# A change to a kernel

A Trainium2 kernel in raw Bass. Each change is traced through the code before it is run; then its result is given, and at the end why.

## The inputs

The reference program's inputs, by name, type and shape:

~~~text
x: float32 [16, 128, 256]
ctx_2048: float32 [16, 128, 256]
L0_attn_Wq: float32 [256, 256]
L0_attn_bq: float32 [256]
L0_attn_Wk: float32 [64, 256]
L0_attn_bk: float32 [64]
L0_attn_Wv: float32 [64, 256]
L0_attn_bv: float32 [64]
L0_attn_Wo: float32 [256, 256]
L0_attn_bo: float32 [256]
L0_attn_q_gain: float32 [16]
L0_xattn_time_decay: float32 [256]
L0_xattn_time_first: float32 [256]
L0_ffn_up_weight: float32 [1024, 256]
L0_ffn_down_weight: float32 [256, 1024]
L0_ffn_up_scale: float32 [1024]
L0_ffn_down_scale: float32 [256]
L0_ffn_output_scale: float32 [1]
~~~

## The kernel

This version passes the check below. Parts that the changes do not touch are left out, as marked.

~~~python
from contextlib import ExitStack
import numpy as np
import concourse.bass as bass
from concourse import mybir
ALU = mybir.AluOpType
ACT = mybir.ActivationFunctionType
F32 = mybir.dt.float32
F16 = mybir.dt.float16
BF16 = mybir.dt.bfloat16
I32 = mybir.dt.int32
AX_X = mybir.AxisListType.X
B, S, D = 16, 128, 256
H, KVH = 16, 4
HD = D // H
KVD = KVH * HD
NQK = H + KVH
QK = NQK * HD
DFF = 1024
T = 2
PAIRS = B // T
NC = D // 128
NJ = DFF // 128
E = D + 2 * KVD
REP = H // KVH
VW = 32
QTR = 32
BR = 96
HB = REP + 1
BLOCKS = T * HB + T
SEG = S + 1
MASKED = -1e30
RMS_EPS = 1.1920929e-07
LN_EPS = 1e-5
GAIN_LIMIT = 16.0
U_MAX = 60.0
U_MIN = -50.0
K_UP = 20.0
def build(nc, x, xT, ctxT, wqkv, biases, gains, wo, decay_in, first_in, up, down, up_s, down_s, out_s,
          rope_cos, rope_sin, ident_in, out):
    with ExitStack() as ctx:
        def sb(name, shape, dt=F32):
            return ctx.enter_context(nc.sbuf_tensor(name, shape, dt))
        def sem(name):
            return ctx.enter_context(nc.semaphore(name))
        banks = ctx.enter_context(nc.psum_tensor("banks", [128, 8, 512], F32))
        HID_N = 2
        XT_N = 4
        X_N = 3
        CTX_N = 2
        V_N = 4
        SQ_N = 1
        RSC_N = 2
        ROPE_N = 1
        ROT_N = 2
        QN_N = 2
        STACK_N = 3
        ROWS_N = 3
        PROBS_N = 3
        ATT_N = 1
        R1_N = 2
        X1_N = 2
        MV_N = 2
        KE_N = 2
        Z_N = 2
        X2_N = 3
        R3_N = 2
        OUT_N = 2
# ... lines 68 to 123 left out
        row_max = sb("row_max", [128, T * KVH, REP])
        shift = sb("shift", [128, S])
        probs = sb("probs", [128, PROBS_N, KVH, REP, S])
        prec = sb("prec", [128, T, H])
        att_un = sb("att_un", [128, T, REP, S])
        att = sb("att", [128, ATT_N, T, H, HD])
        attT_sb = sb("attT_sb", [128, NC, T, 128])
        r1 = sb("r1", [128, R1_N, T, D])
        x1 = sb("x1", [128, X1_N, T, D])
        stats = [sb(f"stats{n}", [128, MV_N, T, 3]) for n in range(3)]
        veps = [sb(f"veps{n}", [128, MV_N, T]) for n in range(3)]
        rstd = [sb(f"rstd{n}", [128, MV_N, T]) for n in range(3)]
        offset = [sb(f"offset{n}", [128, MV_N, T]) for n in range(3)]
        ke = sb("ke", [128, KE_N, NC, 2, T, SEG])
        state = sb("state", [128, 2 * NC * T * SEG + 1])
        ratio = sb("ratio", [128, NC, 2, T, S])
        newt = sb("newt", [128, NC, T, S])
        rec0 = sb("rec0", [128, NC, T, S])
        ny = sb("ny", [128, NC, T, S])
        z = sb("z", [128, Z_N, T, D])
        x2 = sb("x2", [128, X2_N, T, D])
        x2hi = sb("x2hi", [128, NC, T, S], F16)
        x2lo = sb("x2lo", [128, NC, T, S], F16)
        hid = sb("hid", [128, HID_N, 2, T * S])
        hid_hi = sb("hid_hi", [128, NJ, T * S], F16)
        hid_lo = sb("hid_lo", [128, NJ, T * S], F16)
        r3 = sb("r3", [128, R3_N, T, D])
        outb = sb("outb", [128, OUT_N, T, D])
        up_f = sb("up_f", [128, NC, DFF])
        dn_f = sb("dn_f", [128, NJ, D])
        tables = probs[:, 0].rearrange("p g j s -> p (g j s)")
        masked_f = tables[:, 0:4 * REP * QTR].rearrange("p (u j q) -> p u j q", u=4, j=REP)
        maskq_f = tables[:, 1024:1024 + REP * S].rearrange("p (j s) -> p j s", j=REP)
        later_f = probs[:, 1]
        spare = probs[0:BR, 2].rearrange("p g j s -> p (g j s)")
        bias_in = spare[:, 0:E + D]
        bias_rest = spare[:, E + D:2 * (E + D)]
        names = dict(
            qkv_mm=1, scores_mm=8, pv_mm=8, un_tr=2, attT_tr=1, wo_mm=1, x1T_tr=1, ny_tr=1, x2T_tr=1, up_mm=4, dn_mm=4,
            rows_mm=8, rows_max=8, max_tr=1, shift_done=1,
            v_out=1, sq_done=1, ssum_done=1, ln_rms=1, y0_done=1, ysq_done=1, vy_done=1, ny0_done=1,
            rscale_done=1, cos_done=1, sin_done=2, rot_done=1, qn_done=1, hi_done=1, lo_done=1, stack_done=2,
            probs_done=4, un_out=2, prec_done=1, att_done=1, attT_out=1,
            r1_done=1, ag1=1, ve1=1, rs1=1, x1_done=2,
            ek_done=2, kv_done=1, scan_done=1, ratio_done=2, ln_done=1, rec0_done=1, newt_done=1, guess_done=1,
            ny_done=1, z_done=1, ag2=1, ve2=1, rs2=1, x2_done=2,
            x2hi_done=1, x2lo_done=1, hid_done=8, hi0_done=1, hi1_done=1, hi2_done=1, hi3_done=1,
            lo0_done=1, lo1_done=1, lo2_done=1, lo3_done=1,
            o3_done=1, r3_done=1, ag3=1, ve3=1, rs3=1, out_done=2, of1=2, of2=2, of3=2, msq_done=1, vy3_done=1)
        ON = dict(
            qn_done="GGVVGGGV",
            hi_done="AGGGGAGA",
            lo_done="VGVVGGGG",
            stack_done="AVAAAAAA",
            kv_done="VGVVGVGG",
            newt_done="GGGVGGVG",
            guess_done="VVVGGVGV",
            lo2_done="GGGVGGVV",
            r3_done="GGVGVVVV")
        PJ = (0, 2, 4, 0, 2, 0, 6, 2)
        SC = (((2, 6), (2, 4)), ((0, 4), (2, 4)), ((6, 4), (0, 4)), ((2, 4), (6, 4)),
              ((0, 4), (0, 4)), ((4, 2), (2, 4)), ((6, 4), (6, 2)), ((2, 0), (4, 6)))
        PV = ((6, 7), (2, 3), (0, 1), (6, 7), (0, 1), (2, 3), (2, 3), (0, 1))
        AC = (6, 2, 0, 7, 0, 0, 5, 6)
        WO = (6, 2, 1, 6, 4, 4, 3, 3)
        X1 = (3, 6, 6, 6, 4, 2, 6, 5)
        YT = (0, 7, 0, 5, 3, 5, 3, 5)
        X2 = (7, 5, 6, 2, 7, 3, 7, 0)
        DN = (1, 4, 5, 6, 0, 1, 4, 6)
        UP = ((7, 6, 1, 0), (6, 5, 4, 7), (6, 2, 3, 4), (2, 4, 3, 3),
              (7, 2, 0, 1), (4, 7, 5, 6), (4, 7, 5, 6), (7, 5, 1, 7))
        IN_SBUF = ((0, 0, 1, 0), (0, 0, 1, 0), (0, 0, 1, 0), (0, 0, 1, 0),
                   (0, 0, 1, 0), (0, 0, 1, 0), (0, 0, 1, 0), (0, 0, 1, 0))
        LAST_IN_PSUM = (0, 0, 0, 0, 0, 0, 0, 1)
        WHOLE = ()
        FIRST = 2
        first_bank = banks[:, FIRST:FIRST + 2].rearrange("p b f -> p (b f)").bitcast(F16)
        sems = {n: sem(n) for n in names if n not in ON}
        sems.update({n + on: sem(n + on) for n in ON for on in sorted(set(ON[n]))})
        slots = dict(xT_in=XT_N, x_in=X_N, ctx_in=CTX_N, rows_in=ROWS_N, stored=OUT_N)
        moved = {n: [sem(f"{n}{k}") for k in range(slots[n])] for n in slots}
        project_in = [sem(f"project_in{c}") for c in range(NC)]
        first_xT_in = [sem(f"first_xT_in{c}") for c in range(NC)]
        idle_ready = sem("idle_ready")
        ident_half = sem("ident_half")
        first_tr = sem("first_tr")
        first_out = sem("first_out")
        bias_in_done = sem("bias_in_done")
        bias_out_in = sem("bias_out_in")
        bias_out_ready = sem("bias_out_ready")
        gains_in = sem("gains_in")
        rope_in = sem("rope_in")
        params_in = sem("params_in")
        wo_in = sem("wo_in")
        up_in = sem("up_in")
        down_in = sem("down_in")
        ident_done = sem("ident_done")
        bias_ones = sem("bias_ones")
        bias_ready = sem("bias_ready")
        eps_ready = sem("eps_ready")
        value_ready = sem("value_ready")
        masks_made = sem("masks_made")
        masks_ready = sem("masks_ready")
        pads_ready = sem("pads_ready")
        guard_ready = sem("guard_ready")
        gain_ready = sem("gain_ready")
        small_ready = sem("small_ready")
        rates_ready = sem("rates_ready")
        now_ready = sem("now_ready")
        decay_ready = sem("decay_ready")
        up_ready = sem("up_ready")
        dn_signs = sem("dn_signs")
        dn_ready = sem("dn_ready")
        def signal(name, p):
            return sems[name + ON[name][p]] if name in ON else sems[name]
        def done(eng, name, p, k=None):
            k = names[name] if k is None else k
            before = ON[name][:p].count(ON[name][p]) if name in ON else p
            eng.wait_ge(signal(name, p), before * names[name] + k)
        def turn(name, p):
            return p - 1 if name in ("rows_in", "xT_in") else p
        def arrival(name, p):
            return moved[name][turn(name, p) % slots[name]]
        def landed(eng, name, p):
            eng.wait_ge(arrival(name, p), 16 * (turn(name, p) // slots[name] + 1))
        def hidden(p, n):
            if n in WHOLE:
                return hid[:, p % HID_N]
            if IN_SBUF[p][n]:
                return hid[:, sum(IN_SBUF[q][n] for q in range(p)) % HID_N]
            return banks[:, UP[p][n]].rearrange("p (j s) -> p j s", j=2)
        def down_of(j):
            return dn_f[:, j] if j // 2 in WHOLE else dn_sb[:, j]
        def scaled(p):
            return banks[:, DN[p]].rearrange("p (t d) -> p t d", t=T) if LAST_IN_PSUM[p] else r3[:, p % R3_N]
        def alone(eng):
            eng.nop(nofuse=True)
# ... lines 261 to 264 left out
        PARAMS = 16 * len(params)
        ROPE_IN = 16 * len(rope_loads)
        GAINS = 7
        WARM = 8
        SMALL = 6
        MASKS = 8
        GUARDS = 3
# ... lines 272 to 274 left out
            def load_xT(p):
                sp.dma_start(xT_sb[:, p % XT_N], xT[p]).then_inc(arrival("xT_in", p), 16)
            def load_x(p):
                sp.dma_start(x_sb[:, p % X_N], x[p]).then_inc(arrival("x_in", p), 16)
            def load_ctx(p):
                sp.dma_start(ctxT_sb[:, p % CTX_N], ctxT[p]).then_inc(arrival("ctx_in", p), 16)
            def head_rows(p):
                done(sp, "stack_done", p)
                sp.dma_start_transpose(rows[:, p % ROWS_N], stack[:, p % STACK_N].rearrange("p b g r d -> p (b g r d)"))\
                    .then_inc(arrival("rows_in", p), 16)
            def store(p):
                done(sp, "out_done", p)
                sp.dma_start(out[p], outb[:, p % OUT_N]).then_inc(arrival("stored", p), 16)
# ... lines 288 to 365 left out
            def first_rows():
                done(pe, "stack_done", 0)
                pe.wait_ge(ident_half, 1)
                for b in range(BLOCKS):
                    mm = nc.tensor.transpose(first_bank[:, b * 128:(b + 1) * 128],
                                             stack[:, 0, b].rearrange("p g r d -> p (g r d)"), id_h[:])
                mm.then_inc(first_tr, 1)
            def rows_there(p):
                if p == 0:
                    pe.wait_ge(first_out, 2)
                else:
                    landed(pe, "rows_in", p)
# ... lines 378 to 422 left out
            def products(p, t):
                done(pe, "probs_done", p, 2 * (t + 1))
                if t == 0:
                    done(pe, "v_out", p)
                    if p == 0:
                        pe.wait_ge(value_ready, 1)
                for g in range(KVH):
                    r = VW * g
                    nc.tensor.matmul(banks[r:r + VW, PV[p][t], :], v_sb[:, p % V_N, t, g, :],
                                     probs[:, (T * p + t) % PROBS_N, g].rearrange("p j s -> p (j s)"),
                                     start=True, stop=True).then_inc(sems["pv_mm"], 1)
            def attention_to_tokens(p, t):
                done(pe, "un_out", p, t + 1)
                if p == 0 and t == 0:
                    pe.wait_ge(ident_done, 16)
                for j in range(REP):
                    mm = nc.tensor.transpose(banks[:, PV[p][t], j * 128:(j + 1) * 128], att_un[:, t, j, :], id_f[:])
                mm.then_inc(sems["un_tr"], 1)
            def attention_to_channels(p):
                done(pe, "att_done", p)
                a = att[:, p % ATT_N].rearrange("p t h d -> p t (h d)")
                for c in range(NC):
                    for t in range(T):
                        mm = nc.tensor.transpose(banks[:, AC[p], (2 * c + t) * 128:(2 * c + t + 1) * 128],
                                                 a[:, t, c * 128:(c + 1) * 128], id_f[:])
                mm.then_inc(sems["attT_tr"], 1)
            def project_out(p):
                done(pe, "attT_out", p)
                if p == 0:
                    pe.wait_ge(wo_in, 16)
                    pe.wait_ge(bias_out_ready, 4)
                nc.tensor.matmul(banks[:, WO[p]], ones_b[:], bias_rows[:, E:E + D].unsqueeze(1).to_broadcast([BR, T, D]),
                                 start=True, stop=False)
                for t in range(T):
                    for c in range(NC):
                        mm = nc.tensor.matmul(banks[:, WO[p], t * D:(t + 1) * D], attT_sb[:, c, t, :], wo_sb[:, c, :],
                                              start=False, stop=(t == T - 1 and c == NC - 1))
                mm.then_inc(sems["wo_mm"], 1)
            def x1_to_channels(p):
                done(pe, "x1_done", p)
                for c in range(NC):
                    for t in range(T):
                        mm = nc.tensor.transpose(banks[:, X1[p], (2 * c + t) * 128:(2 * c + t + 1) * 128],
                                                 x1[:, p % X1_N, t, c * 128:(c + 1) * 128], id_f[:])
                mm.then_inc(sems["x1T_tr"], 1)
            def mixed_to_tokens(p):
                done(pe, "ny_done", p)
                for t in range(T):
                    for c in range(NC):
                        mm = nc.tensor.transpose(banks[:, YT[p], t * D + c * 128:t * D + (c + 1) * 128], ny[:, c, t, :],
                                                 id_f[:])
                mm.then_inc(sems["ny_tr"], 1)
            def x2_to_channels(p):
                done(pe, "x2_done", p)
                for c in range(NC):
                    for t in range(T):
                        mm = nc.tensor.transpose(banks[:, X2[p], (2 * c + t) * 128:(2 * c + t + 1) * 128],
                                                 x2[:, p % X2_N, t, c * 128:(c + 1) * 128], id_f[:])
                mm.then_inc(sems["x2T_tr"], 1)
# ... lines 482 to 782 left out
        def _(act):
# ... lines 784 to 789 left out
            def masks():
                act.wait_ge(masks_made, 2)
                for u in range(4):
                    r = QTR * u
                    nc.scalar.activation(masked[r:r + QTR], masked_f[r:r + QTR, u], ACT.Copy).then_inc(masks_ready, 1)
                    nc.scalar.activation(later[r:r + QTR], later_f[r:r + QTR, u], ACT.Copy).then_inc(masks_ready, 1)
            def decay_rates():
                act.wait_ge(params_in, PARAMS)
                nc.scalar.activation(tdec2[:], tdec[:], ACT.Exp).then_inc(rates_ready, 1)
                act.wait_ge(rates_ready, 1)
                nc.scalar.activation(tdec[:], tdec2[:], ACT.Exp, scale=-1.0).then_inc(rates_ready, 1)
            def now_gains():
                act.wait_ge(small_ready, SMALL)
                nc.scalar.activation(now_gain[:], u_clip[:], ACT.Exp).then_inc(now_ready, 1)
            def up_signs():
                act.wait_ge(up_in, 16)
                nc.scalar.activation(up_sb[:], up_f[:], ACT.Sign).then_inc(up_ready, 1)
            def down_signs():
                act.wait_ge(down_in, 16)
                nc.scalar.activation(dn_f[:], dn_f[:], ACT.Sign).then_inc(dn_signs, 1)
            def down_weights():
                act.wait_ge(dn_signs, 1)
                act.wait_ge(small_ready, SMALL)
                for j in range(NJ):
                    nc.scalar.activation(down_of(j), dn_f[:, j], ACT.Copy, scale=ups_pow[:, j:j + 1]).then_inc(dn_ready, 1)
            def squares(p):
                done(act, "qkv_mm", p)
                nc.scalar.activation(sq[:, p % SQ_N].rearrange("p (t h) d -> p t (h d)", t=T), banks[:, PJ[p]:PJ[p] + T, 0:QK],
                                     ACT.Square, scale=HD ** -0.5).then_inc(sems["sq_done"], 1)
            def take_values(p):
                done(act, "qkv_mm", p)
                nc.scalar.activation(v_sb[:, p % V_N, :, :, 0:HD],
                                     banks[:, PJ[p]:PJ[p] + T, QK:E].rearrange("p t (g d) -> p t g d", g=KVH),
                                     ACT.Copy).then_inc(sems["v_out"], 1)
            def mean_log(p):
                done(act, "ssum_done", p)
                if p == 0:
                    act.wait_ge(eps_ready, 3)
                nc.scalar.activation(lnms[:], ssum[:], ACT.Ln, bias=rms_eps[:, 0:1]).then_inc(sems["ln_rms"], 1)
            def first_root(p):
                done(act, "ln_rms", p)
                nc.scalar.activation(y0[:], lnms[:], ACT.Exp, scale=-0.5).then_inc(sems["y0_done"], 1)
            def high_heads(p):
                done(act, "qn_done", p)
                nc.scalar.activation(stack[:, p % STACK_N, 0:T * HB, :, 0, :].rearrange("p b g d -> p (b g) d"),
                                     qn[:, p % QN_N], ACT.Copy).then_inc(signal("hi_done", p), 1)
            def swap_keys(p):
                done(act, "lo_done", p)
                done(act, "hi_done", p)
                k = stack[:, p % STACK_N, 0:T * HB].rearrange("p (t b) g r d -> p t b g r d", t=T)[:, :, REP]
                for to, of in ((0, 1), (1, 0)):
                    nc.scalar.activation(stack[:, p % STACK_N, T * HB:BLOCKS, :, to, :], k[:, :, :, of, :], ACT.Copy)\
                        .then_inc(signal("stack_done", p), 1)
            def first_rows_out():
                act.wait_ge(first_tr, 1)
                half = 8
                nc.scalar.activation(rows[:, 0, 0:half].rearrange("p b s -> p (b s)"), first_bank[:, 0:half * 128], ACT.Copy)\
                    .then_inc(first_out, 1)
            def exps(p, t, h):
                done(act, "scores_mm", p, KVH * (t + 1))
                b = SC[p][t][h]
                nc.scalar.activation(probs[:, (T * p + t) % PROBS_N, 2 * h:2 * h + 2].rearrange("p n j s -> p n (j s)"),
                                     banks[:, b:b + 2], ACT.Exp).then_inc(sems["probs_done"], 1)
            def take_products(p, t):
                done(act, "pv_mm", p, KVH * (t + 1))
                nc.scalar.activation(att_un[:, t].rearrange("p j s -> p (j s)"), banks[:, PV[p][t]], ACT.Copy)\
                    .then_inc(sems["un_out"], 1)
            def take_channels(p):
                done(act, "attT_tr", p)
                nc.scalar.activation(attT_sb[:].rearrange("p c t s -> p (c t s)"), banks[:, AC[p]], ACT.Copy)\
                    .then_inc(sems["attT_out"], 1)
            def keys(p):
                done(act, "x1T_tr", p)
                if p == 0:
                    act.wait_ge(small_ready, SMALL)
                for c in range(NC):
                    nc.scalar.activation(ke[:, p % KE_N, c, 1, :, 0:S], banks[:, X1[p], c * T * S:(c + 1) * T * S]
                                         .rearrange("p (t s) -> p t s", t=T), ACT.Exp, bias=k_bias[:, c:c + 1])\
                        .then_inc(sems["ek_done"], 1)
            def log_den(p):
                done(act, "ratio_done", p)
                nc.scalar.activation(newt[:], ratio[:, :, 1], ACT.Ln).then_inc(sems["ln_done"], 1)
            def first_rec(p):
                done(act, "ln_done", p)
                nc.scalar.activation(rec0[:], newt[:], ACT.Exp, scale=-1.0).then_inc(sems["rec0_done"], 1)
            def high_x2(p):
                done(act, "x2T_tr", p)
                nc.scalar.activation(x2hi[:].rearrange("p c t s -> p (c t s)"), banks[:, X2[p]], ACT.Copy)\
                    .then_inc(sems["x2hi_done"], 1)
            def relu(p, n):
                done(act, "up_mm", p, n + 1)
                if p == 0 and n == 0:
                    act.wait_ge(small_ready, SMALL)
                for s in range(2):
                    j = 2 * n + s
                    nc.scalar.activation(hidden(p, n)[:, s], banks[:, UP[p][n], s * T * S:(s + 1) * T * S],
                                         ACT.Relu, scale=ups_man[:, j:j + 1]).then_inc(sems["hid_done"], 1)
            def high_bits(p, n):
                done(act, "hid_done", p, 2 * n + 2)
                nc.scalar.activation(hid_hi[:, 2 * n:2 * n + 2], hidden(p, n), ACT.Copy)\
                    .then_inc(signal(f"hi{n}_done", p), 1)
            def normed(n, p):
                done(act, f"rs{n + 1}", p)
                done(act, f"of{n + 1}", p)
                rows_of, to, name = ((r1[:, p % R1_N], x1[:, p % X1_N], "x1_done"), (z[:, p % Z_N], x2[:, p % X2_N], "x2_done"),
                                     (r3[:, p % R3_N], outb[:, p % OUT_N], "out_done"))[n]
                for t in range(T):
                    nc.scalar.activation(to[:, t], rows_of[:, t, :], ACT.Identity, bias=offset[n][:, p % MV_N, t:t + 1],
                                         scale=rstd[n][:, p % MV_N, t:t + 1]).then_inc(signal(name, p), 1)
            masks()
            squares(0)
# ... lines 901 to 1115 left out
            high_bits(6, 1)
            done(act, "r3_done", 4)
            normed(1, 7)
            done(act, "lo2_done", 5)
# ... lines 1120 to 1140 left out
        @block.gpsimd
        def _(pool):
            def small_tables():
                nc.gpsimd.memset(half_neg[:], -0.5).then_inc(eps_ready, 1)
                nc.gpsimd.memset(rms_eps[:], RMS_EPS).then_inc(eps_ready, 1)
                nc.gpsimd.memset(zero[:], 0.0).then_inc(eps_ready, 1)
            def value_ones():
                nc.gpsimd.memset(v_sb[:].rearrange("p n t g d -> p (n t g) d")[:, :, HD:VW], 1.0).then_inc(value_ready, 1)
            def mask_tables():
                pool.wait_ge(eps_ready, 3)
                nc.gpsimd.affine_select(out=tables[:, 0:512], in_=zero[:].to_broadcast([128, 512]),
                                        compare_op=ALU.is_ge, fill=pool.to_reg(MASKED),
                                        base=-1, pattern=[[QTR, 4], [0, REP], [1, QTR]], channel_multiplier=-1)\
                    .then_inc(masks_made, 1)
                nc.gpsimd.affine_select(out=later_f.rearrange("p u h s -> p (u h s)"), in_=zero[:].to_broadcast([128, 16 * S]),
                                        compare_op=ALU.is_ge, fill=pool.to_reg(1.0),
                                        base=0, pattern=[[-QTR, 4], [QTR, 4], [-1, S]], channel_multiplier=1)\
                    .then_inc(masks_made, 1)
            def scan_pads():
                nc.gpsimd.memset(ke[:].rearrange("p b c a t s -> p (b c a t) s")[:, :, S:SEG], 0.0).then_inc(pads_ready, 1)
                nc.gpsimd.memset(state[:, 0:1], 0.0).then_inc(pads_ready, 1)
                nc.gpsimd.memset(shift[:], 0.0).then_inc(pads_ready, 1)
            def half_identity():
                pool.wait_ge(ident_done, 16)
                nc.gpsimd.tensor_copy(id_h[:], id_f[:]).then_inc(ident_half, 1)
            def split_out_biases():
                pool.wait_ge(bias_out_in, 16)
                rows_of, rest, to = bias_in[:, E:E + D], bias_rest[:, E:E + D], bias_rows[:, E:E + D]
                nc.gpsimd.tensor_copy(to, rows_of).then_inc(bias_out_ready, 1)
                pool.wait_ge(bias_out_ready, 1)
                nc.gpsimd.tensor_tensor(rest, rows_of, to, ALU.subtract).then_inc(bias_out_ready, 1)
                pool.wait_ge(bias_out_ready, 2)
                nc.gpsimd.tensor_copy(to[0:64], rest[0:64]).then_inc(bias_out_ready, 1)
                pool.wait_ge(bias_out_ready, 3)
                nc.gpsimd.tensor_tensor(to[0:32], rest[0:32], to[0:32], ALU.subtract).then_inc(bias_out_ready, 1)
            def guard_tables():
                pool.wait_ge(pads_ready, 3)
                pool.wait_ge(ident_done, 16)
                nc.gpsimd.affine_select(out=maskq_f.rearrange("p j s -> p (j s)"), in_=zero[:].to_broadcast([128, REP * S]),
                                        compare_op=ALU.is_ge, fill=pool.to_reg(MASKED),
                                        base=0, pattern=[[0, REP], [-1, S]], channel_multiplier=1)\
                    .then_inc(guard_ready, 1)
                nc.gpsimd.tensor_copy(id_b[:], id_f[:]).then_inc(guard_ready, 1)
                pool.wait_ge(guard_ready, 2)
                nc.gpsimd.tensor_copy(maskq_sb[:], maskq_f).then_inc(guard_ready, 1)
            def decays():
                pool.wait_ge(rates_ready, 2)
                for c in range(NC):
                    nc.gpsimd.tensor_copy(dec_sb[:, c].rearrange("p a t s -> p (a t s)"),
                                          tdec[:, c:c + 1].to_broadcast([128, 2 * T * SEG])).then_inc(decay_ready, 1)
                pool.wait_ge(decay_ready, 2)
                nc.gpsimd.memset(dec_sb[:].rearrange("p c a t s -> p (c a t) s")[:, :, S:SEG], 0.0).then_inc(decay_ready, 1)
            def inverse_root(n, p):
                done(pool, f"ag{n + 1}", p)
                if p == 0 and n == 0:
                    pool.wait_ge(eps_ready, 3)
                alone(pool)
                nc.gpsimd.tensor_scalar(veps[n][:, p % MV_N], stats[n][:, p % MV_N, :, 2], 1.0 / D, LN_EPS, ALU.mult, ALU.add)\
                    .then_inc(sems[f"ve{n + 1}"], 1)
            def root(n, p):
                done(pool, f"ve{n + 1}", p)
                nc.gpsimd.tensor_tensor(rstd[n][:, p % MV_N], veps[n][:, p % MV_N], half_neg[:], ALU.pow)\
                    .then_inc(sems[f"rs{n + 1}"], 1)
            def scale_heads(p):
                done(pool, "rscale_done", p)
                done(pool, "rot_done", p)
                nc.gpsimd.tensor_tensor(qn[:, p % QN_N], rot[:, p % ROT_N], rscale[:, p % RSC_N].unsqueeze(2)
                                        .to_broadcast([128, T * NQK, HD]), ALU.mult).then_inc(signal("qn_done", p), 1)
            def high_heads(p):
                done(pool, "qn_done", p)
                nc.gpsimd.tensor_copy(stack[:, p % STACK_N, 0:T * HB, :, 0, :].rearrange("p b g d -> p (b g) d"),
                                      qn[:, p % QN_N]).then_inc(signal("hi_done", p), 1)
            def low_heads(p):
                done(pool, "hi_done", p)
                heads = stack[:, p % STACK_N, 0:T * HB].rearrange("p b g r d -> p (b g) r d")
                nc.gpsimd.tensor_tensor(heads[:, :, 1], qn[:, p % QN_N], heads[:, :, 0], ALU.subtract)\
                    .then_inc(signal("lo_done", p), 1)
            def keys_by_context(p):
                landed(pool, "ctx_in", p)
                done(pool, "ek_done", p)
                k = ke[:, p % KE_N]
                nc.gpsimd.tensor_tensor(k[:, :, 0, :, 0:S], k[:, :, 1, :, 0:S], ctxT_sb[:, p % CTX_N], ALU.mult)\
                    .then_inc(signal("kv_done", p), 1)
            def den_by_rec(p):
                done(pool, "rec0_done", p)
                nc.gpsimd.tensor_tensor(newt[:], ratio[:, :, 1], rec0[:], ALU.mult).then_inc(signal("newt_done", p), 1)
            def num_by_rec(p):
                done(pool, "rec0_done", p)
                nc.gpsimd.tensor_tensor(ratio[:, :, 0], ratio[:, :, 0], rec0[:], ALU.mult).then_inc(signal("guess_done", p), 1)
            def low_bits(p, n):
                done(pool, f"hi{n}_done", p)
                nc.gpsimd.tensor_tensor(hid_lo[:, 2 * n:2 * n + 2], hidden(p, n),
                                        hid_hi[:, 2 * n:2 * n + 2], ALU.subtract).then_inc(signal(f"lo{n}_done", p), 1)
            def add_out(p):
                done(pool, "o3_done", p)
                nc.gpsimd.tensor_tensor(r3[:, p % R3_N], r3[:, p % R3_N], x2[:, p % X2_N], ALU.add)\
                    .then_inc(signal("r3_done", p), 1)
            nc.gpsimd.memset(idle[:], 0.0).then_inc(idle_ready, 1)
            small_tables()
            mask_tables()
            value_ones()
            scan_pads()
            half_identity()
            split_out_biases()
            guard_tables()
            scale_heads(0)
            scale_heads(1)
            high_heads(1)
            low_heads(1)
            high_heads(2)
            high_heads(3)
            scale_heads(4)
            decays()
            inverse_root(0, 0)
            high_heads(4)
            low_heads(4)
            root(0, 0)
            inverse_root(0, 1)
            scale_heads(5)
            root(0, 1)
            low_heads(5)
            den_by_rec(0)
            scale_heads(6)
            inverse_root(0, 2)
            high_heads(6)
            root(0, 2)
            low_heads(6)
            inverse_root(1, 0)
            root(1, 0)
            keys_by_context(1)
            den_by_rec(1)
            low_bits(0, 2)
            low_heads(7)
            inverse_root(0, 3)
            den_by_rec(2)
            inverse_root(1, 1)
            root(1, 1)
            inverse_root(0, 4)
            root(0, 3)
            root(0, 4)
            add_out(0)
            inverse_root(1, 2)
            root(1, 2)
            keys_by_context(4)
            inverse_root(0, 5)
            root(0, 5)
            low_bits(1, 2)
            num_by_rec(3)
            add_out(1)
            den_by_rec(4)
            inverse_root(1, 3)
            num_by_rec(4)
            root(1, 3)
            inverse_root(2, 0)
            inverse_root(2, 1)
            low_bits(2, 2)
            inverse_root(0, 6)
            root(2, 0)
            root(0, 6)
            root(2, 1)
            inverse_root(1, 4)
            den_by_rec(5)
            root(1, 4)
            inverse_root(0, 7)
            root(0, 7)
            inverse_root(2, 2)
            root(2, 2)
            keys_by_context(6)
            inverse_root(1, 5)
            root(1, 5)
            keys_by_context(7)
            num_by_rec(6)
            low_bits(4, 2)
            add_out(3)
            inverse_root(1, 6)
            root(1, 6)
            den_by_rec(7)
            low_bits(5, 2)
            inverse_root(1, 7)
            root(1, 7)
            inverse_root(2, 3)
            root(2, 3)
            inverse_root(2, 4)
            root(2, 4)
            inverse_root(2, 5)
            root(2, 5)
            inverse_root(2, 6)
            root(2, 6)
            inverse_root(2, 7)
            root(2, 7)
        @block.vector
        def _(dve):
            nc.vector.memset(ones_b[:], 0.0).then_inc(bias_ones, 1)
            dve.wait_ge(bias_ones, 1)
            for r in (0, 32, 64):
                nc.vector.memset(ones_b[r:r + 1], 1.0).then_inc(bias_ones, 1)
            def split(a, b, landing, ready):
                dve.wait_ge(landing, 16)
                nc.vector.tensor_copy(bias_rows[:, a:b], bias_in[:, a:b]).then_inc(ready, 1)
                dve.wait_ge(ready, 1)
                nc.vector.tensor_tensor(bias_rest[:, a:b], bias_in[:, a:b], bias_rows[:, a:b], ALU.subtract).then_inc(ready, 1)
                dve.wait_ge(ready, 2)
                nc.vector.tensor_copy(bias_rows[0:64, a:b], bias_rest[0:64, a:b]).then_inc(ready, 1)
                dve.wait_ge(ready, 3)
                nc.vector.tensor_tensor(bias_rows[0:32, a:b], bias_rest[0:32, a:b], bias_rows[0:32, a:b], ALU.subtract)\
                    .then_inc(ready, 1)
            def split_biases():
                split(0, E, bias_in_done, bias_ready)
            def gains_constants():
                nc.vector.memset(gain_b[:], -0.5).then_inc(gain_ready, 1)
                dve.wait_ge(gains_in, 16)
                nc.vector.tensor_tensor(gain_sq[:], gain_in[:], gain_in[:], ALU.mult).then_inc(gain_ready, 1)
                dve.wait_ge(gain_ready, 2)
                nc.vector.tensor_reduce(gain_top[:], gain_sq[:], AX_X, ALU.max).then_inc(gain_ready, 1)
                nc.vector.tensor_scalar(gain_b[:, :, 0:H], gain_in[:].unsqueeze(1).to_broadcast([128, T, H]),
                                        -0.5 * HD ** -0.5, None, ALU.mult).then_inc(gain_ready, 1)
                dve.wait_ge(gain_ready, 4)
                nc.vector.tensor_scalar(small_f[:], gain_top[:], GAIN_LIMIT * GAIN_LIMIT, None, ALU.is_le)\
                    .then_inc(gain_ready, 1)
                dve.wait_ge(gain_ready, 5)
                nc.vector.tensor_scalar(flags[:, 0:1], small_f[:], 0.5, None, ALU.is_gt).then_inc(gain_ready, 1)
                nc.vector.tensor_scalar(flags[:, 1:2], small_f[:], 0.5, None, ALU.is_lt).then_inc(gain_ready, 1)
            def small_constants():
                dve.wait_ge(params_in, PARAMS)
                nc.vector.tensor_scalar(u_clip[:], tfirst[:], U_MAX, U_MIN, ALU.min, ALU.max).then_inc(small_ready, 1)
                nc.vector.tensor_scalar(ups_pow[:].bitcast(I32), ups_sb[:].bitcast(I32), 0x7F800000, None,
                                        ALU.bitwise_and).then_inc(small_ready, 1)
                nc.vector.tensor_scalar(ups_man[:].bitcast(I32), ups_sb[:].bitcast(I32), -0x7F800001, 0x3F800000,
                                        ALU.bitwise_and, ALU.bitwise_or).then_inc(small_ready, 1)
                nc.vector.tensor_scalar(dsc_b[:], dsc_b[:], osc_b[:, 0:1], None, ALU.mult).then_inc(small_ready, 1)
                dve.wait_ge(small_ready, 4)
                nc.vector.tensor_scalar(u_rest[:], u_clip[:], -1.0, K_UP, ALU.mult, ALU.add).then_inc(small_ready, 1)
                dve.wait_ge(small_ready, 5)
                nc.vector.tensor_scalar(k_bias[:], u_rest[:], K_UP, None, ALU.min).then_inc(small_ready, 1)
            def row_maxima(p):
                a = SC[p][0][0]
                for n in range(T * KVH):
                    done(dve, "rows_mm", p, n + 1)
                    nc.vector.tensor_reduce(row_max[:, n], banks[:, a].rearrange("p (j s) -> p j s", j=REP), AX_X,
                                            ALU.max).then_inc(sems["rows_max"], 1)
                done(dve, "max_tr", p)
                nc.vector.tensor_scalar(shift[0:T * H], banks[0:T * H, a + 1, 0:S], -1.0, None, ALU.mult)\
                    .then_inc(sems["shift_done"], 1)
            def head_sums(p):
                done(dve, "sq_done", p)
                nc.vector.tensor_reduce(ssum[:], sq[:, p % SQ_N], AX_X, ALU.add).then_inc(sems["ssum_done"], 1)
            def newton_rms(p):
                done(dve, "y0_done", p)
                if p == 0:
                    dve.wait_ge(gain_ready, GAINS)
                nc.vector.tensor_tensor(ysq[:], y0[:], y0[:], ALU.mult).then_inc(signal("ysq_done", p), 1)
                done(dve, "ysq_done", p)
                nc.vector.scalar_tensor_tensor(vy[:], ssum[:], RMS_EPS, ysq[:], ALU.add, ALU.mult)\
                    .then_inc(signal("vy_done", p), 1)
                done(dve, "vy_done", p)
                nc.vector.scalar_tensor_tensor(ny0[:], vy[:], 3.0, y0[:], ALU.subtract, ALU.mult)\
                    .then_inc(signal("ny0_done", p), 1)
                done(dve, "ny0_done", p)
                nc.vector.tensor_tensor(rscale[:, p % RSC_N], ny0[:], gain_b[:].rearrange("p t h -> p (t h)"), ALU.mult)\
                    .then_inc(signal("rscale_done", p), 1)
            def rope_sines(p):
                done(dve, "qkv_mm", p)
# ... lines 1403 to 1408 left out
                half = HD // 2
                for to, of in ((0, half), (half, 0)):
                    s = sin_sb[:, to:to + half].unsqueeze(1).unsqueeze(1).to_broadcast([128, T, NQK, half])
                    nc.vector.tensor_tensor(to_rows[:, :, :, to:to + half], q[:, :, :, of:of + half], s, ALU.mult)\
                        .then_inc(sems["sin_done"], 1)
            def rope_cosines(p):
                done(dve, "sin_done", p)
                q = banks[:, PJ[p]:PJ[p] + T, 0:QK].rearrange("p t (h d) -> p t h d", d=HD)
                nc.vector.tensor_tensor(q, q, cos_sb[:].unsqueeze(1).unsqueeze(1).to_broadcast([128, T, NQK, HD]), ALU.mult)\
                    .then_inc(sems["cos_done"], 1)
            def rope_sum(p):
                done(dve, "cos_done", p)
                done(dve, "sin_done", p)
                nc.vector.tensor_tensor(rot[:, p % ROT_N].rearrange("p (t h) d -> p t (h d)", t=T),
                                        banks[:, PJ[p]:PJ[p] + T, 0:QK],
                                        rope_b[:, p % ROPE_N].rearrange("p (t h) d -> p t (h d)", t=T), ALU.add)\
                    .then_inc(sems["rot_done"], 1)
            def first_rows_out():
                dve.wait_ge(first_tr, 1)
                half = 8
                nc.vector.tensor_copy(rows[:, 0, half:BLOCKS].rearrange("p b s -> p (b s)"),
                                      first_bank[:, half * 128:BLOCKS * 128]).then_inc(first_out, 1)
            def scale_heads(p):
                done(dve, "rscale_done", p)
                done(dve, "rot_done", p)
                nc.vector.tensor_tensor(qn[:, p % QN_N], rot[:, p % ROT_N], rscale[:, p % RSC_N].unsqueeze(2)
                                        .to_broadcast([128, T * NQK, HD]), ALU.mult).then_inc(signal("qn_done", p), 1)
            def low_heads(p):
                done(dve, "hi_done", p)
                heads = stack[:, p % STACK_N, 0:T * HB].rearrange("p b g r d -> p (b g) r d")
                nc.vector.tensor_tensor(heads[:, :, 1], qn[:, p % QN_N], heads[:, :, 0], ALU.subtract)\
                    .then_inc(signal("lo_done", p), 1)
            def swap_keys(p):
                done(dve, "lo_done", p)
                done(dve, "hi_done", p)
                k = stack[:, p % STACK_N, 0:T * HB].rearrange("p (t b) g r d -> p t b g r d", t=T)[:, :, REP]
                for to, of in ((0, 1), (1, 0)):
                    nc.vector.tensor_copy(stack[:, p % STACK_N, T * HB:BLOCKS, :, to, :], k[:, :, :, of, :])\
                        .then_inc(signal("stack_done", p), 1)
            def attend_norm(p):
                done(dve, "un_tr", p)
                o = banks[:, PV[p][0]:PV[p][0] + T].rearrange("p t (j g d) -> p (t j) g d", j=REP, g=KVH)
                nc.vector.reciprocal(prec[:].rearrange("p t (j g) -> p (t j) g", j=REP), o[:, :, :, HD])\
                    .then_inc(sems["prec_done"], 1)
                done(dve, "prec_done", p)
                nc.vector.tensor_tensor(att[:, p % ATT_N].rearrange("p t (j g) d -> p (t j) g d", j=REP), o[:, :, :, 0:HD],
                                        prec[:].rearrange("p t (j g) -> p (t j) g", j=REP).unsqueeze(3)
                                        .to_broadcast([128, T * REP, KVH, HD]), ALU.mult).then_inc(sems["att_done"], 1)
            def residual(p):
                done(dve, "wo_mm", p)
                landed(dve, "x_in", p)
                nc.vector.tensor_tensor(r1[:, p % R1_N].rearrange("p t d -> p (t d)"), banks[:, WO[p]],
                                        x_sb[:, p % X_N].rearrange("p t d -> p (t d)"), ALU.add).then_inc(sems["r1_done"], 1)
            def moments(n, p):
                done(dve, ("r1_done", "z_done", "r3_done")[n], p)
                rows_of = (r1[:, p % R1_N], z[:, p % Z_N], r3[:, p % R3_N])[n]
                nc.vector.bn_stats(stats[n][:, p % MV_N].rearrange("p t k -> p (t k)"), rows_of.rearrange("p t d -> p d t"))\
                    .then_inc(sems[f"ag{n + 1}"], 1)
            def offsets(n, p):
                done(dve, f"rs{n + 1}", p)
                nc.vector.scalar_tensor_tensor(offset[n][:, p % MV_N], stats[n][:, p % MV_N, :, 1], -1.0, rstd[n][:, p % MV_N],
                                               ALU.mult, ALU.mult).then_inc(signal(f"of{n + 1}", p), T)
            def normed(n, p):
                done(dve, f"rs{n + 1}", p)
                rows_of, to, name = ((r1[:, p % R1_N], x1[:, p % X1_N], "x1_done"), (z[:, p % Z_N], x2[:, p % X2_N], "x2_done"),
                                     (r3[:, p % R3_N], outb[:, p % OUT_N], "out_done"))[n]
                for t in range(T):
                    nc.vector.tensor_scalar(to[:, t], rows_of[:, t, :], stats[n][:, p % MV_N, t, 1:2], rstd[n][:, p % MV_N, t:t + 1],
                                            ALU.subtract, ALU.mult).then_inc(signal(name, p), 1)
            W = NC * T * SEG
            def scan(p):
                done(dve, "kv_done", p)
                if p == 0:
                    dve.wait_ge(decay_ready, 3)
                    dve.wait_ge(pads_ready, 3)
                nc.vector.tensor_tensor_scan(state[:, 1:2 * W + 1], dec_sb[:].rearrange("p c a t s -> p (c a t s)"),
                                             ke[:, p % KE_N].rearrange("p c a t s -> p (c a t s)"), 0.0, ALU.mult, ALU.add)\
                    .then_inc(sems["scan_done"], 1)
            def mix(p):
                done(dve, "scan_done", p)
                if p == 0:
                    dve.wait_ge(now_ready, 1)
                for c in range(NC):
                    nc.vector.scalar_tensor_tensor(
                        ratio[:, c].rearrange("p a t s -> p (a t) s"),
                        ke[:, p % KE_N, c].rearrange("p a t s -> p (a t) s")[:, :, 0:S], now_gain[:, c:c + 1],
                        state[:, 0:2 * W].rearrange("p (c n s) -> p c n s", c=NC, s=SEG)[:, c, :, 0:S],
                        ALU.mult, ALU.add).then_inc(sems["ratio_done"], 1)
            def keys_by_context(p):
                landed(dve, "ctx_in", p)
                done(dve, "ek_done", p)
                k = ke[:, p % KE_N]
                nc.vector.tensor_tensor(k[:, :, 0, :, 0:S], k[:, :, 1, :, 0:S], ctxT_sb[:, p % CTX_N], ALU.mult)\
                    .then_inc(signal("kv_done", p), 1)
            def den_by_rec(p):
                done(dve, "rec0_done", p)
                nc.vector.tensor_tensor(newt[:], ratio[:, :, 1], rec0[:], ALU.mult).then_inc(signal("newt_done", p), 1)
            def num_by_rec(p):
                done(dve, "rec0_done", p)
                nc.vector.tensor_tensor(ratio[:, :, 0], ratio[:, :, 0], rec0[:], ALU.mult).then_inc(signal("guess_done", p), 1)
            def refine(p):
                done(dve, "newt_done", p)
                done(dve, "guess_done", p)
                nc.vector.scalar_tensor_tensor(ny[:], newt[:], 2.0, ratio[:, :, 0], ALU.subtract, ALU.mult)\
                    .then_inc(sems["ny_done"], 1)
            def add_mixed(p):
                done(dve, "ny_tr", p)
                done(dve, "x1_done", p)
                nc.vector.tensor_tensor(z[:, p % Z_N].rearrange("p t d -> p (t d)"), x1[:, p % X1_N].rearrange("p t d -> p (t d)"),
                                        banks[:, YT[p]], ALU.subtract).then_inc(sems["z_done"], 1)
            def low_x2(p):
                done(dve, "x2hi_done", p)
                nc.vector.tensor_tensor(x2lo[:].rearrange("p c t s -> p (c t s)"), banks[:, X2[p]],
                                        x2hi[:].rearrange("p c t s -> p (c t s)"), ALU.subtract)\
                    .then_inc(sems["x2lo_done"], 1)
            def low_bits(p, n):
                done(dve, f"hi{n}_done", p)
                nc.vector.tensor_tensor(hid_lo[:, 2 * n:2 * n + 2], hidden(p, n),
                                        hid_hi[:, 2 * n:2 * n + 2], ALU.subtract).then_inc(signal(f"lo{n}_done", p), 1)
            def scale_out(p):
                done(dve, "dn_mm", p)
                nc.vector.tensor_tensor(scaled(p), banks[:, DN[p]].rearrange("p (t d) -> p t d", t=T),
                                        dsc_b[:].unsqueeze(1).to_broadcast([128, T, D]), ALU.mult)\
                    .then_inc(sems["o3_done"], 1)
            def add_out(p):
                done(dve, "o3_done", p)
                nc.vector.tensor_tensor(r3[:, p % R3_N], scaled(p), x2[:, p % X2_N], ALU.add)\
                    .then_inc(signal("r3_done", p), 1)
            split_biases()
            gains_constants()
# ... lines 1539 to 1725 left out
            done(dve, "ratio_done", 6)
            scan(7)
            low_x2(5)
            low_bits(4, 0)
            den_by_rec(6)
            normed(2, 1)
            refine(6)
            done(dve, "out_done", 1)
            scale_out(3)
            low_bits(4, 1)
            add_mixed(6)
            moments(1, 6)
            mix(7)
            low_bits(4, 3)
            moments(2, 3)
            offsets(1, 6)
            low_bits(5, 0)
            low_bits(5, 1)
            num_by_rec(7)
            refine(7)
            low_x2(6)
            landed(dve, "stored", 0)
            normed(2, 2)
            add_mixed(7)
            done(dve, "out_done", 2)
            scale_out(4)
            moments(1, 7)
            low_bits(5, 3)
            add_out(4)
            offsets(1, 7)
            low_bits(6, 0)
            moments(2, 4)
            landed(dve, "stored", 1)
            normed(2, 3)
            low_bits(6, 1)
            low_x2(7)
            done(dve, "out_done", 3)
            scale_out(5)
            add_out(5)
            low_bits(6, 2)
            low_bits(6, 3)
            moments(2, 5)
            landed(dve, "stored", 2)
            normed(2, 4)
            low_bits(7, 0)
            done(dve, "out_done", 4)
            scale_out(6)
            low_bits(7, 1)
            low_bits(7, 2)
            add_out(6)
            low_bits(7, 3)
            landed(dve, "stored", 3)
            normed(2, 5)
            moments(2, 6)
            scale_out(7)
            done(dve, "out_done", 5)
            add_out(7)
            moments(2, 7)
            landed(dve, "stored", 4)
            normed(2, 6)
            landed(dve, "stored", 5)
            normed(2, 7)
def kernel(x, ctx_2048, L0_attn_Wq, L0_attn_bq, L0_attn_Wk, L0_attn_bk, L0_attn_Wv, L0_attn_bv, L0_attn_Wo,
           L0_attn_bo, L0_attn_q_gain, L0_xattn_time_decay, L0_xattn_time_first, L0_ffn_up_weight,
           L0_ffn_down_weight, L0_ffn_up_scale, L0_ffn_down_scale, L0_ffn_output_scale):
    import concourse.bacc as bacc
    from concourse.bass_utils import run_bass_kernel_spmd
    def a(v):
        return np.asarray(v)
    order = np.arange(H).reshape(KVH, REP).transpose(1, 0).reshape(H)
    wq = a(L0_attn_Wq).reshape(H, HD, D)[order].reshape(D, D)
    bq = a(L0_attn_bq).reshape(H, HD)[order].reshape(D)
    def chunked(w):
        return np.ascontiguousarray(w.reshape(-1, 128, w.shape[1]).transpose(1, 0, 2))
    def to_channels(v):
        return np.ascontiguousarray(a(v).reshape(PAIRS, T, S, NC, 128).transpose(0, 4, 3, 1, 2))
    inv_freq = (np.float32(1.0) / np.float32(10000.0) ** (np.arange(0, HD, 2, dtype=np.float32) / np.float32(HD)))
    freqs = np.outer(np.arange(S, dtype=np.float32), inv_freq.astype(np.float32)).astype(np.float32)
    cos, sin = np.cos(freqs), np.sin(freqs)
    arrays = {
        "x": np.ascontiguousarray(a(x).reshape(PAIRS, T, S, D).transpose(0, 2, 1, 3)),
        "xT": to_channels(x),
        "ctxT": to_channels(ctx_2048),
        "wqkv": chunked(np.concatenate([wq, a(L0_attn_Wk), a(L0_attn_Wv)]).T),
        "biases": np.concatenate([bq, a(L0_attn_bk), a(L0_attn_bv), a(L0_attn_bo)]),
        "gains": a(L0_attn_q_gain)[order],
        "wo": chunked(a(L0_attn_Wo).T.reshape(H, HD, D)[order].reshape(D, D)),
        "decay_in": np.ascontiguousarray(a(L0_xattn_time_decay).reshape(NC, 128).T),
        "first_in": np.ascontiguousarray(a(L0_xattn_time_first).reshape(NC, 128).T),
        "up": chunked(a(L0_ffn_up_weight).T),
        "down": chunked(a(L0_ffn_down_weight).T),
        "up_s": np.ascontiguousarray(a(L0_ffn_up_scale).reshape(NJ, 128).T),
        "down_s": a(L0_ffn_down_scale),
        "out_s": a(L0_ffn_output_scale),
        "rope_cos": np.concatenate([cos, cos], 1).astype(np.float32),
        "rope_sin": np.concatenate([sin, -sin], 1).astype(np.float32),
        "ident_in": np.eye(128, dtype=np.float32),
    }
    nc = bacc.Bacc("TRN2", target_bir_lowering=False, num_devices=1)
    args = [nc.dram_tensor(f"{n}_dram", v.shape, F32, kind="ExternalInput").ap() for n, v in arrays.items()]
    result = nc.dram_tensor("out_dram", (PAIRS, S, T, D), F32, kind="ExternalOutput").ap()
    build(nc, *args, result)
    r = run_bass_kernel_spmd(nc, [{f"{n}_dram": v for n, v in arrays.items()}], core_ids=[0])
    got = r.results[0]["out_dram"]
    return np.ascontiguousarray(got.reshape(PAIRS, S, T, D).transpose(0, 2, 1, 3)).reshape(B, S, D)
~~~

## The check

Each version is built for the chip and then run in the instruction-level simulator with its race detector on. The run must end, and the outputs must be finite and agree with the reference within bounds. A version can fail by a data race, a semaphore race, a deadlock, NaN or inf, wrong values, a read of memory that it has not written, or a refusal by the build. The simulator fills memory that was never written with NaN and refuses most reads of bytes that still belong to an earlier tile.

## Change 1, to the kernel above

~~~diff
--- before.py
+++ after.py
@@ -1196,7 +1196,7 @@
                     pool.wait_ge(eps_ready, 3)
                 alone(pool)
                 nc.gpsimd.tensor_scalar(veps[n][:, p % MV_N], stats[n][:, p % MV_N, :, 2], 1.0 / D, LN_EPS, ALU.mult, ALU.add)\
-                    .then_inc(sems[f"ve{n + 1}"], 1)
+                    .then_inc(signal(f"ve{n + 1}", p), 1)
             def root(n, p):
                 done(pool, f"ve{n + 1}", p)
                 nc.gpsimd.tensor_tensor(rstd[n][:, p % MV_N], veps[n][:, p % MV_N], half_neg[:], ALU.pow)\
@@ -1326,7 +1326,6 @@
             root(2, 5)
             inverse_root(2, 6)
             root(2, 6)
-            inverse_root(2, 7)
             root(2, 7)
         @block.vector
         def _(dve):
@@ -1464,6 +1463,10 @@
                 rows_of = (r1[:, p % R1_N], z[:, p % Z_N], r3[:, p % R3_N])[n]
                 nc.vector.bn_stats(stats[n][:, p % MV_N].rearrange("p t k -> p (t k)"), rows_of.rearrange("p t d -> p d t"))\
                     .then_inc(sems[f"ag{n + 1}"], 1)
+            def variances(n, p):
+                done(dve, f"ag{n + 1}", p)
+                nc.vector.tensor_scalar(veps[n][:, p % MV_N], stats[n][:, p % MV_N, :, 2], 1.0 / D, LN_EPS, ALU.mult, ALU.add)\
+                    .then_inc(signal(f"ve{n + 1}", p), 1)
             def offsets(n, p):
                 done(dve, f"rs{n + 1}", p)
                 nc.vector.scalar_tensor_tensor(offset[n][:, p % MV_N], stats[n][:, p % MV_N, :, 1], -1.0, rstd[n][:, p % MV_N],
@@ -1781,6 +1784,7 @@
             done(dve, "out_done", 5)
             add_out(7)
             moments(2, 7)
+            variances(2, 7)
             landed(dve, "stored", 4)
             normed(2, 6)
             landed(dve, "stored", 5)
~~~

### Trace

1. The hunks in order:
 - Pool `inverse_root`: the increment target goes from `sems[f"ve{n + 1}"]` to `signal(f"ve{n + 1}", p)`.
 - Pool program: `inverse_root(2, 7)` is removed, and `root(2, 7)` now directly follows `root(2, 6)`.
 - Vector: new `variances(n, p)` waits ag, reads `stats[n]` column 2, writes `veps[n][:, p % 2]`, increments ve.
 - Vector program: `variances(2, 7)` goes between `moments(2, 7)` and `landed(dve, "stored", 4)`.

2. Which semaphore does `signal("ve3", p)` return? The code is `return sems[name + ON[name][p]] if name in ON else sems[name]`. The keys of `ON` are qn_done, hi_done, lo_done, stack_done, kv_done, newt_done, guess_done, lo2_done and r3_done. None is ve3, so both engines get the one `sems["ve3"]`. The first hunk alone alters nothing, and there is no missing key.

3. Does the count still suffice? `done(pool, "ve3", p)` computes `before = p` and waits for p + 1.
 - First: `root(2, 0)` waits 1, after Pool increments for p = 0 and 1 are queued.
 - Middle: `root(2, 3)` waits 4, after Pool's fourth.
 - Last: `root(2, 7)` waits 8. Pool supplies seven (p = 0..6), and Vector supplies one.
 The total reaches 8. `variances(2, 7)` waits ag3 >= 8, met by `moments(2, 7)` just before it. No cycle appears: that work needs nothing from `root(2, 7)`, and `normed(2, 7)` comes afterwards. No deadlock.

4. Is the new instruction legal, and is its data ordered? Both operands are fp32 SBUF tensors starting at partition 0, with one tensor input and two immediates, as in the Pool form. The column `[:, p % MV_N, :, 2]` is written by `bn_stats` of p = 7 in slot 1, and the ag3 wait orders that same-engine read after write. The Trainium skill's VectorE page says the DRAIN does not make such a read safe; the wait does.

5. Can the write of `veps[2]` slot 1 meet an older reader? The previous owner is p = 5, read by Pool `root(2, 5)`, which increments rs3 to 6. Vector's `normed(2, 5)` begins with `done(dve, "rs3", 5)`, a wait for 6, and precedes `moments(2, 6)` and hence `variances(2, 7)`. The overwrite is ordered. Pool's `inverse_root(2, 6)` and `root(2, 6)` use slot 0, so their bytes are disjoint. `root(2, 7)` reads slot 1 only after 8 increments, the Vector one necessarily among them. No data race on slot 1.

6. Can Vector's increment stand in for a Pool one? The tail on Pool is `inverse_root(2, 6)`, `root(2, 6)`, `root(2, 7)`. `root(2, 6)` waits ve3 >= 7, meant to be Pool's own p = 0..6. After `root(2, 5)` the value is 6. `inverse_root(2, 6)` waits ag3 >= 7 and then raises ve3. Vector, after `moments(2, 6)`, issues `scale_out(7)`, `done(dve, "out_done", 5)`, `add_out(7)`, `moments(2, 7)`, `variances(2, 7)`. Which of these waits requires Pool's seventh ve3 increment?
 - `scale_out(7)` waits dn_mm from TensorE.
 - `done(dve, "out_done", 5)` waits for the outputs of p = 5, needing rs3 only to 6.
 - `add_out(7)` waits o3_done, incremented by Vector.
 - `moments(2, 7)` waits r3_done for p = 7, whose `ON` letter is V.
 - `variances(2, 7)` waits ag3 >= 8, from Vector.
 The first wait tied to p = 6, `done(dve, "rs3", 6)` in `normed(2, 6)`, stands after the new increment. Printed lines therefore leave Pool's increment for p = 6 and Vector's for p = 7 unordered.

7. Does Pool queue order rescue the wait? `root(2, 6)` sits behind `inverse_root(2, 6)` on one queue, but the Trainium skill's GPSIMD page says completion gates what waits on the semaphore and does not hold back the next Pool instruction. With ve3 at 6, Vector's increment can make 7 while `inverse_root(2, 6)` is unfinished, and `root(2, 6)` could read `veps[2]` slot 0 early. The wait for 7 is thus meetable by different increments.

8. Could an omitted line order it? dn_mm for p = 7 depends on TensorE code in `ffn_down`, partly left out. Nothing printed ties that chain to ve3 of p = 6; its known inputs are hidden bits and weights. By contrast, r3_done and lo2_done, which also alternate engines, have a semaphore per engine through `ON`. ve3 lacks that separation.

9. Weighing: counts, slot reuse, operands and values hold. In ordinary timing Pool's small operation probably finishes first, so wrong values or a hang are unlikely. The first fault expected is the race detector's report on ve3: wait 7 in `root(2, 6)` against the unordered Vector increment. The possible early veps read is a consequence of that same wait. Forecast: a semaphore race.

Verdict before the run: it fails with a semaphore race (chance of passing: 7 in 100).

### Result

The version failed with a semaphore race.

~~~text
SemaphoreRace: DVE (I-5749) increments semaphore 160:ve3 from 7 to 8 and is not ordered after Pool (I-4941)'s wait for it >= 7, which can be met by Pool (I-4939) (incremented it to 7) and also by this update: on hardware the wait may pass after either.
~~~

## Trying a fix

Steps 6 and 7 found it. DVE (I-5749) is `variances(2, 7)`, Pool (I-4941) the wait of `root(2, 6)` for ve3 >= 7, and Pool (I-4939) `inverse_root(2, 6)`. A DVE wait for that seventh increment before its own supplies the missing order.

~~~diff
--- before.py
+++ after.py
@@ -1785,4 +1785,5 @@
             add_out(7)
             moments(2, 7)
+            done(dve, "ve3", 6)
             variances(2, 7)
             landed(dve, "stored", 4)
~~~

`done(dve, "ve3", 6)` waits for 7, so DVE's increment is ordered after all seven that `root(2, 6)` counts, and the final 8 still suffices. The new risk is a deadlock, but `inverse_root(2, 6)` needs ag3 >= 7 from `moments(2, 6)`, which stands earlier on DVE, and the Pool work before it needs no later DVE instruction. A fault hidden by the first remains possible but unlikely. Chance of passing: 93 in 100.

The patched version passed the check.

The pass confirms that the added wait closes the race on ve3 and causes no deadlock; the patched version was not run on a chip. The patch cures the fault and keeps the moved step on Vector. It gives up one overlap: `variances(2, 7)` can no longer run before Pool's `inverse_root(2, 6)` has finished. The forecast's statement about earlier Pool work rests partly on left-out ScalarE and TensorE lines.

## Why change 1 failed

For a wait for at least a count, an increment that it did not count is safe when it is ordered after the wait, or after the increments that the wait counted. Vector's eighth increment was ordered after neither. `done(dve, "ve3", 6)` gives the second order, so the increment needs no tie to the wait in `root(2, 6)`. In the first kernel Pool made all eight increments itself, from one queue.

On a chip the wait can pass early, as the message says. Whether veps would then be read stale is unclear. The GPSIMD page gives stale reads across different cores, but both Pool instructions start at partition 0 over the same 128 partitions, so each core reads what it wrote. Neither the run nor the printed code shows whether a core's own write has landed by then. Not run.

The trace in hindsight. The forecast of the trace was right. Step 6 decided it, by listing Vector's waits before `variances(2, 7)` and finding none tied to Pool's seventh increment.

Step 7 overreaches in "`root(2, 6)` could read `veps[2]` slot 0 early". The GPSIMD page it rests on ties stale reads to partitions that a different core wrote, and here the writer and reader share start 0 and 128 partitions. The early pass of the wait stands; the stale read is not shown. Step 9 repeats it as a consequence.

Step 8 calls `ffn_down` partly left out, but no line of a function by that name is printed; the code that raises dn_mm is wholly among the omitted lines. The message settles that no order hides there. The counts of 7 from Pool, 1 from Vector and 8 for `root(2, 7)` recount correctly, and the patched version leaves them as they are.

To carry over. When one instance of a repeated step moves to another engine but keeps its counting semaphore, check every earlier threshold: the new engine's increment must be ordered after each wait that it could meet, or after the increments that the wait counts, or needs its own semaphore.
